# A change to a kernel

A Trainium2 kernel in raw Bass for eight cores. Each change is traced through the code before it is run; then its result is given, and at the end why.

## The inputs

The reference program's inputs, by name, type and shape, before any split over the cores:

~~~text
L0_attn_x: float32 [16, 256, 128]
L0_attn_in_proj_w: float32 [512, 128]
L0_attn_conv_w: float32 [256, 1, 4]
L0_attn_conv_b: float32 [256]
L0_attn_x_proj_w: float32 [40, 256]
L0_attn_dt_proj_w: float32 [256, 8]
L0_attn_dt_proj_b: float32 [256]
L0_attn_A_log: float32 [256, 16]
L0_attn_D: float32 [256]
L0_attn_out_proj_w: float32 [128, 256]
L0_attn_ln1_g: float32 [128]
L0_attn_ln1_b: float32 [128]
L0_attn_ln2_g: float32 [128]
L0_attn_ln2_b: float32 [128]
L0_attn_ffn_w1: float32 [512, 128]
L0_attn_ffn_b1: float32 [512]
L0_attn_ffn_w2: float32 [128, 512]
L0_attn_ffn_b2: float32 [128]
L0_ffn_Wg: float32 [8, 128, 512]
L0_ffn_Wu: float32 [8, 128, 512]
L0_ffn_Wd: float32 [8, 512, 128]
~~~

## The kernel

This version passes the check below. Parts that the changes do not touch are left out, as marked.

~~~python
from contextlib import ExitStack
import concourse.bass as bass
from concourse import mybir
F32 = mybir.dt.float32
F32R = mybir.dt.float32r
ALU = mybir.AluOpType
ACT = mybir.ActivationFunctionType
CORES = 8
P = 128
EPS = 1e-5
DMA = 16
TAPS = 4
NS = 16
PACK = {}
_at = 0
for _name, _n in (("g1", 1), ("b1", 1), ("g2", 1), ("b2", 1), ("conv_b", 2),
                  ("dt_b", 2), ("D", 2), ("ffn_b1", 4), ("A_log", 32)):
    PACK[_name] = (_at, _at + _n)
    _at += _n
PACKED = _at
PE_AT = {"sum_quad 0": 3.5, "sum_quad 1": 5.86, "sum_quad 2": 8.5, "sum_quad 3": 10.39, "out_proj": 11.14,
         "turn_h": 12.78, "ffn1 0": 13.001, "ffn1 1": 13.05, "ffn2 0": 13.13, "ffn1 2": 13.252,
         "ffn2 1": 13.253, "ffn1 3": 13.253, "ffn2 2": 13.752, "ffn2 3": 13.86,
         "turn_x": 15.2, "turn_y": 18.22}
DVE_AT = {"scan 0": -4.22, "read 0": -4.11, "scan 1": -3.11, "read 1": -2.11, "scan 2": -1.12, "scan 3": -0.7,
          "scan 4": -0.65, "read 2": -0.16, "read 3": 0.53, "read 4": 0.59, "scan 5": 1.19, "add_quad 0": 1.64,
          "scan 6": 1.74, "read 5": 1.74, "scan 7": 1.84, "read 6": 2.64, "scan 8": 2.74, "read 7": 2.95,
          "scan 9": 3.44, "scan 10": 3.63, "read 8": 3.64, "add_quad 1": 3.64, "read 9": 4.24, "read 10": 4.44,
          "scan 11": 4.84, "scan 12": 5.43, "read 11": 6.42, "scan 13": 6.52, "scan 14": 6.63, "read 12": 6.67,
          "add_quad 2": 6.73, "scan 15": 7.04, "read 13": 7.05, "read 14": 7.14, "read 15": 8.99,
          "add_quad 3": 8.991, "gate": 9.64, "norm2": 10.03, "norm2_end": 11.311, "norm3": 13.56,
          "norm3_end": 13.561, "split_x": 14.42, "norm4": 18.92, "norm4_end": 19.67}
ACT_AT = {"split_hi 5": 2.5, "split_hi 6": 3, "split_down 0": 8.36, "split_down 1": 9, "split_hi 7": 9.39,
          "split_down 2": 10, "split_down 3": 11.25, "split_down 4": 11.25, "turned_h": 12.25, "relu 0": 12.35,
          "relu 1": 12.59, "relu 2": 12.98, "relu 3": 13.001, "split_down 5": 13.5, "split_down 6": 14.25,
          "split_down 7": 14.5, "high_x": 14.78, "take_sum": 17.14}
POOL_AT = {"rsqrt 1 0": -0.89, "rsqrt 2 0": 4.11, "first 0": 5.5, "second 0": 7.25, "first 1": 9.11,
           "second 1": 11, "first 2": 14.5, "second 2": 15.74, "split_lo 5": 15.74, "first 3": 15.74,
           "split_lo 6": 15.74, "split_lo 7": 15.74, "split_down 0": 15.741, "residuals": 15.742,
           "rsqrt 1 1": 15.743, "split_down 1": 15.75, "split_down 2": 15.753, "split_down 3": 15.9,
           "split_down 4": 15.91, "rsqrt 2 1": 15.99, "split_down 5": 15.99, "split_down 6": 15.99,
           "split_down 7": 15.99}
def placed(table, start, end):
    for key in sorted((k for k, at in table.items() if start <= at < end), key=table.get):
        name, *numbers = key.split()
        yield name, [int(n) for n in numbers]
def build(nc, x, packed, conv_rows, win, xproj, dtproj, wout, w1, w2, ffn_b2, wg, wu, wd, bc_dram, out):
    NCH, L, DM = x.shape
    NE, _, FF = wg.shape
    NJ = L // P
    DI = win.shape[1] // 2
    NT = DI // P
    WIDE = NT * L
    FT = FF // P
    PAIRS = NE * FT // 2
    FFT = w1.shape[1] // P
    BC = 2 * NS
    XP = xproj.shape[1]
    LO = 64
    DA_RING, W_RING, H_RING, HC_RING, STAGE_RING, B_RING, C_RING = 14, 6, 3, 4, 3, 4, 4
    NQ = NS // 2
    NR = NS // 4
    TOTAL = NCH * NS
    SPLITS = range(PAIRS - 2, NCH * PAIRS - 2)
    assert DM == P and NT == 2 and NCH == 2 and NJ == 2 and WIDE == 512
    with ExitStack() as ctx:
        def sb(name, shape, dt=F32):
            return ctx.enter_context(nc.sbuf_tensor(name, shape, dt))
        def bank(name):
            return ctx.enter_context(nc.psum_tensor(name, [P, 512], F32))
        def sem(name):
            return ctx.enter_context(nc.semaphore(name))
        par = sb("par", [P, PACKED])
        a_neg = sb("a_neg", [P, NT, NS])
        win_sb = sb("win_sb", [P, 2 * DI])
        wconv = sb("wconv", [P, TAPS, DI])
        xproj_sb = sb("xproj_sb", [P, NT, XP])
        dtw = sb("dtw", [XP, DI])
        dtw_hi = sb("dtw_hi", [XP, DI], F32R)
        dtw_lo = sb("dtw_lo", [XP, DI], F32R)
        wout_sb = sb("wout_sb", [P, NT, DM])
        w1_sb = sb("w1_sb", [P, FFT * P])
        w2_sb = sb("w2_sb", [P, FFT, DM])
        b2_rows = sb("b2_rows", [P, DM])
        w_stage = sb("w_stage", [P, STAGE_RING, 2, FF])
        w_hi = sb("w_hi", [P, NE, 2, FF], F32R)
        w_lo = sb("w_lo", [P, NE, 2, FF], F32R)
        w_down = sb("w_down", [P, NE, FF])
        ident = sb("ident", [P, P])
        ident_r = sb("ident_r", [P, P], F32R)
        diag_d = sb("diag_d", [P, NT, P])
        idle = sb("idle", [P, 256], mybir.dt.bfloat16)
        pick = sb("pick", [XP, BC])
        pick_r = sb("pick_r", [XP, BC], F32R)
        minus_half = sb("minus_half", [P, NJ])
        xf = sb("xf", [P, NCH, NJ, DM])
        xb = sb("xb", [P, NCH, NJ, DM])
        xn = sb("xn", [P, NCH, NJ, DM])
        xnT = sb("xnT", [P, NCH, TAPS - 1 + L])
        xc = sb("xc", [P, NCH, WIDE])
        sz = sb("sz", [P, NCH, WIDE])
        bc = sb("bc", [XP, NCH, L], F32R)
        dt = sb("dt", [P, NCH, WIDE])
        u = sb("u", [P, NCH, WIDE])
        bc_raw = dtw[0:BC, :]
        b_rep = sb("b_rep", [P, B_RING, 2 * L])
        c_rep = sb("c_rep", [P, C_RING, 2 * L])
        with ExitStack() as scans_only:
            dA = scans_only.enter_context(nc.sbuf_tensor("dA", [P, DA_RING, NT, L], F32))
            w = scans_only.enter_context(nc.sbuf_tensor("w", [P, W_RING, WIDE], F32))
        wd_hi = sb("wd_hi", [P, NE, FF], F32R)
        wd_lo = sb("wd_lo", [P, NE, FF], F32R)
        hm_hi = sb("hm_hi", [P, 2, 2 * L], F32R)
        hm_lo = sb("hm_lo", [P, 2, 2 * L], F32R)
        assert 2 * NE * FF + 4 * 2 * L == (DA_RING + W_RING) * WIDE
        h = sb("h", [P, H_RING, WIDE])
        hc = sb("hc", [P, HC_RING, WIDE])
        conv_sb = hc[:, 0:2, :].rearrange("p a b -> p (a b)")
        y2 = win_sb
        x1 = sb("x1", [P, L])
        xs = dt[:, :, 0:L]
        hT = sb("hT", [P, L])
        fh = wconv
        x_hi = sb("x_hi", [P, NCH, L], F32R)
        x_lo = sb("x_lo", [P, NCH, L], F32R)
        sg = sb("sg", [P, 2, 2 * L])
        hm = sb("hm", [P, 2, 2 * L])
        yT = hT
        res = xn
        stats = sb("stats", [P, 4, NCH, NJ, 6])
        mv = sb("mv", [P, 4, NCH, NJ, 2])
        ve = sb("ve", [P, 4, NCH, NJ])
        rstd = sb("rstd", [P, 4, NCH, NJ])
        ps_g = [bank("ps_g0"), bank("ps_g1")]
        ps_u = [bank("ps_u0"), bank("ps_u1")]
        ps_m = bank("ps_m")
        ps_b = bank("ps_b")
        ps_c = bank("ps_c")
        ps_y = bank("ps_y")
        ps_cs = [ps_c, ps_b]
        ps_dt = [ps_y, ps_u[0]]
        par_loaded, conv_loaded, win_loaded = sem("par_loaded"), sem("conv_loaded"), sem("win_loaded")
        xproj_loaded, dtw_loaded, tailw_loaded, b2_loaded, xb_ready = sem("xproj_loaded"), sem("dtw_loaded"), sem("tailw_loaded"), sem("b2_loaded"), sem("xb_ready")
        x_loaded = [sem(f"x_loaded{c}") for c in range(NCH)]
        stage_loaded = [sem(f"stage_loaded{r}") for r in range(STAGE_RING)]
        wd_loaded = [sem(f"wd_loaded{e}") for e in range(NE)]
        bc_stored, stored = sem("bc_stored"), sem("stored")
        b_loaded = [sem(f"b_loaded{r}") for r in range(B_RING)]
        c_loaded = [sem(f"c_loaded{r}") for r in range(C_RING)]
        zeroed, ident_made, consts_made, pick_steps = sem("zeroed"), sem("ident_made"), sem("consts_made"), sem("pick_steps")
        a_exp, a_made, diag_made = sem("a_exp"), sem("a_made"), sem("diag_made")
        wconv_made, dtw_split = sem("wconv_made"), sem("dtw_split")
        w_hi_made, w_lo_made = sem("w_hi_made"), sem("w_lo_made")
        wd_hi_made, wd_lo_made = sem("wd_hi_made"), sem("wd_lo_made")
        ln_steps = [sem(f"ln_steps{k}") for k in range(4)]
        ln_var = [sem(f"ln_var{k}") for k in range(4)]
        ln_rstd = [sem(f"ln_rstd{k}") for k in range(4)]
        ln_done = [sem(f"ln_done{k}") for k in range(4)]
        turned = [sem(f"turned{k}") for k in range(4)]
        xnT_ready, conv_done, z_done, xc_ready, sz_ready = (
            sem("xnT_ready"), sem("conv_done"), sem("z_done"), sem("xc_ready"), sem("sz_ready"))
        xproj_done, bc_hi, bc_ready, dt_done = sem("xproj_done"), sem("bc_hi"), sem("bc_ready"), sem("dt_done")
        dt_ready, u_ready = sem("dt_ready"), sem("u_ready")
        b_spread, b_copied, bc_rows, c_spread = sem("b_spread"), sem("b_copied"), sem("bc_rows"), sem("c_spread")
        w_first, dA_ready, w_ready, scanned, read_out, y_summed, dx_added, first_added, second_added, quad_added = (
            sem("w_first"), sem("dA_ready"), sem("w_ready"), sem("scanned"), sem("read_out"), sem("y_summed"), sem("dx_added"),
            sem("first_added"), [sem("second_added_pool"), sem("second_added_dve")], sem("quad_added"))
        y2_ready, out_done, x1_ready, xs_ready, hT_ready, xs1_ready = (
            sem("y2_ready"), sem("out_done"), sem("x1_ready"), sem("xs_ready"), sem("hT_ready"), sem("xs1_ready"))
        ffn1_done, fh_ready, ffn2_done, x2_ready = sem("ffn1_done"), sem("fh_ready"), sem("ffn2_done"), sem("x2_ready")
        x_hi_ready, x_lo_ready = sem("x_hi_ready"), sem("x_lo_ready")
        gates_full, ups_full, silu_ready, hm_ready, hm_hi_ready, hm_lo_ready, down_done = (
            sem("gates_full"), sem("ups_full"), sem("silu_ready"), sem("hm_ready"), sem("hm_hi_ready"),
            sem("hm_lo_ready"), sem("down_done"))
        yT_ready, res_ready = sem("yT_ready"), sem("res_ready")
        def col(name, k=0):
            return par[:, PACK[name][0] + k:PACK[name][0] + k + 1]
        def tile(t):
            return slice(t * L, (t + 1) * L)
        def blk(j):
            return slice(j * P, (j + 1) * P)
        def split_turn(e):
            return (e - SPLITS.start // 2) % NE
        def slot(c, n):
            return hc[:, (n + c * (n // 4)) % HC_RING, :]
        def since(eng, s, value):
            if value > 0:
                eng.wait_ge(s, value)
        def twice(a):
            return a.unsqueeze(1).to_broadcast([P, NT, L])
        def both(a):
            return a.rearrange("p (t l) -> p t l", t=NT)
        block = ctx.enter_context(nc.Block())
        @block.sync
        def _(sp):
            def load_expert(e):
                since(sp, w_hi_made, e - STAGE_RING + 1)
                since(sp, w_lo_made, e - STAGE_RING + 1)
                slot = w_stage[:, e % STAGE_RING, :, :]
                done = stage_loaded[e % STAGE_RING]
                sp.dma_start(slot[:, 0, :], wg[e, :, :]).then_inc(done, DMA)
                sp.dma_start(slot[:, 1, :], wu[e, :, :]).then_inc(done, DMA)
            def load_down(e):
                sp.dma_start(w_down[:, e, :].rearrange("p (k d) -> p k d", d=DM),
                             wd[e, :, :].rearrange("(k p) d -> p k d", p=P)).then_inc(wd_loaded[e], DMA)
            def store_bc(c):
                sp.wait_ge(bc_rows, c + 1)
                sp.dma_start(bc_dram[c, :, :], bc_raw[:, :]).then_inc(bc_stored, DMA)
                sp.wait_ge(bc_stored, DMA * (c + 1))
            def load_b(c, q):
                g = c * NQ + q
                since(sp, w_ready, 2 * (g - B_RING) + 1)
                sp.dma_start(b_rep[:, g % B_RING, :].rearrange("p (i l) -> p i l", i=2),
                             bc_dram[c, 2 * q:2 * q + 2, :].unsqueeze(0).to_broadcast([P, 2, L])
                             ).then_inc(b_loaded[g % B_RING], DMA)
            def load_c(q):
                since(sp, read_out, NS + 2 * (q - C_RING + 1) if q >= C_RING else 0)
                sp.dma_start(c_rep[:, q % C_RING, :].rearrange("p (i l) -> p i l", i=2),
                             bc_dram[1, NS + 2 * q:NS + 2 * q + 2, :].unsqueeze(0).to_broadcast([P, 2, L])
                             ).then_inc(c_loaded[q % C_RING], DMA)
            def store(c):
                sp.wait_ge(res_ready, c + 1)
                sp.dma_start(out[c, :, :].rearrange("(j p) d -> p j d", p=P), res[:, c, :, :]).then_inc(stored, DMA)
            for c in range(NCH):
                sp.dma_start(xf[:, c, :, :], x[c, :, :].rearrange("(j p) d -> p j d", p=P)).then_inc(x_loaded[c], DMA)
                if c == 0:
                    sp.dma_start(win_sb[:, :], win).then_inc(win_loaded, DMA)
            sp.dma_start(xproj_sb[:, :, :], xproj.rearrange("(t p) n -> p t n", p=P)).then_inc(xproj_loaded, DMA)
            sp.dma_start(dtw[:, :], dtproj).then_inc(dtw_loaded, DMA)
            for e in range(STAGE_RING):
                load_expert(e)
            store_bc(0)
            for q in range(1, B_RING):
                load_b(0, q)
            for e in range(STAGE_RING, 6):
                load_expert(e)
            sp.dma_start(wout_sb[:, :, :], wout.rearrange("(t p) n -> p t n", p=P)).then_inc(tailw_loaded, DMA)
            sp.dma_start(w1_sb[:, :], w1).then_inc(tailw_loaded, DMA)
            sp.dma_start(w2_sb[:, :, :], w2.rearrange("(k p) n -> p k n", p=P)).then_inc(tailw_loaded, DMA)
            for q in range(B_RING, NQ):
                load_b(0, q)
            for e in range(NE):
                load_down(e)
            store_bc(1)
            for q in range(NQ):
                load_b(1, q)
                load_c(q)
                if q == NQ - 3:
                    load_expert(6)
                    load_expert(7)
            for c in range(NCH):
                store(c)
            sp.wait_ge(stored, DMA * NCH)
        @block.tensor
        def _(pe):
            mm = nc.tensor.matmul
            def turn(k, c, dst, src):
                for j in range(NJ):
                    last = nc.tensor.transpose(dst[:, blk(j)], src[:, blk(j)], ident[:, :])
                last.then_inc(turned[k], 1)
            def wake(times, dst):
                pe.wait_ge(zeroed, 1)
                for _ in range(times):
                    mm(dst[:, 0:256], idle[:, 0:P], idle[:, :], start=True, stop=True)
            def turn1(c):
                pe.wait_ge(ln_done[0], c + 1)
                pe.wait_ge(ident_made, 1)
                turn(0, c, ps_g[c], xn[:, c, :, :].rearrange("p j d -> p (j d)"))
            def conv(c, t):
                if t == 0:
                    pe.wait_ge(xnT_ready, c + 1)
                since(pe, xc_ready, NT * (c - 1) + t + 1)
                for k in range(TAPS):
                    pe.wait_ge(wconv_made, k + 1)
                    last = mm(ps_u[t][:, 0:L], wconv[:, k, blk(t)], xnT[:, c, k:k + L],
                              start=(k == 0), stop=(k == TAPS - 1))
                last.then_inc(conv_done, 1)
            def z(c):
                pe.wait_ge(xnT_ready, c + 1)
                pe.wait_ge(win_loaded, DMA)
                for t in range(NT):
                    last = mm(ps_g[c][:, tile(t)], win_sb[:, DI + t * P:DI + (t + 1) * P],
                              xnT[:, c, TAPS - 1:], start=True, stop=True)
                last.then_inc(z_done, 1)
            def x_proj(c):
                pe.wait_ge(xc_ready, NT * (c + 1))
                pe.wait_ge(xproj_loaded, DMA)
                since(pe, bc_ready, c)
                for t in range(NT):
                    last = mm(ps_m[0:XP, 0:L], xproj_sb[:, t, :], xc[:, c, tile(t)], start=(t == 0), stop=(t == NT - 1))
                last.then_inc(xproj_done, 1)
            def dt_proj(c):
                pe.wait_ge(bc_ready, c + 1)
                pe.wait_ge(dtw_split, 2)
                since(pe, xc_ready, NT * NCH * c)
                for t in range(NT):
                    mm(ps_dt[c][:, tile(t)], dtw_hi[:, blk(t)], bc[:, c, :], start=True, stop=False)
                    last = mm(ps_dt[c][:, tile(t)], dtw_lo[:, blk(t)], bc[:, c, :], start=False, stop=True)
                last.then_inc(dt_done, 1)
            def spread(dst, c, n0, s):
                for i in range(2):
                    last = mm(dst[:, tile(i)], pick_r[:, n0 + i:n0 + i + 1].to_broadcast([XP, P]), bc[:, c, :],
                              start=True, stop=True)
                last.then_inc(s, 1)
            def spread_b():
                pe.wait_ge(bc_ready, 1)
                spread(ps_b, 0, 0, b_spread)
            def spread_c(q):
                pe.wait_ge(bc_ready, 1)
                if q == 1:
                    pe.wait_ge(w_first, 1)
                since(pe, read_out, 2 * (q - 1))
                spread(ps_cs[q % 2], 0, NS + 2 * q, c_spread)
            def sum_y(q):
                if q == 0:
                    pe.wait_ge(dt_ready, NT)
                    pe.wait_ge(diag_made, NT)
                    for t in range(NT):
                        mm(ps_y[:, tile(t)], diag_d[:, t, :], xc[:, 0, tile(t)], start=(t == 0), stop=False)
                for n in (2 * q, 2 * q + 1):
                    pe.wait_ge(read_out, n + 1)
                    mm(ps_y[:, :], ident[:, :], slot(0, n), start=False, stop=n == NS - 1).then_inc(y_summed, 1)
            def sum_quad(r):
                if r == 0:
                    pe.wait_ge(y2_ready, 1)
                pe.wait_ge(quad_added, r + 1)
                mm(ps_y[:, :], ident[:, :], slot(1, 4 * r), start=(r == 0), stop=(r == NR - 1)).then_inc(y_summed, 1)
            def add_in(a, dst):
                for j in range(NJ):
                    mm(dst[:, blk(j)], ident[:, :], a[:, j, :], start=(j == 0), stop=False)
            def out_proj(c, dst):
                if c == 0:
                    add_in(xf[:, c, :, :], dst)
                pe.wait_ge(y2_ready, c + 1)
                pe.wait_ge(tailw_loaded, 3 * DMA)
                for j in range(NJ):
                    for t in range(NT):
                        last = mm(dst[:, blk(j)], y2[:, t * L + j * P:t * L + (j + 1) * P], wout_sb[:, t, :],
                                  start=(c == 1 and j == 0 and t == 0), stop=(j == NJ - 1 and t == NT - 1))
                last.then_inc(out_done, 1)
            def turn23(k, c, dst):
                pe.wait_ge(ln_done[k], c + 1)
                turn(k, c, dst, xn[:, c, :, :].rearrange("p j d -> p (j d)"))
            def ffn1(c, f, dst):
                if f == 0:
                    pe.wait_ge(hT_ready, c + 1)
                mm(dst[:, 0:L], w1_sb[:, blk(f)], hT[:, :], start=True, stop=True).then_inc(ffn1_done, 1)
            def ffn2(c, f, dst):
                pe.wait_ge(fh_ready, FFT * c + f + 1)
                for j in range(NJ):
                    last = mm(dst[:, blk(j)], fh[:, f, blk(j)], w2_sb[:, f, :], start=(c == 1 and f == 0 and j == 0),
                              stop=(f == FFT - 1 and j == NJ - 1))
                if f == FFT - 1:
                    last.then_inc(ffn2_done, 1)
            def up(c, p):
# ... lines 356 to 358 left out
                if p == 0:
                    pe.wait_ge(x_hi_ready, c + 1)
                since(pe, hm_ready, g - 1)
                for part, dst, s in ((0, ps_g[p % 2], gates_full), (1, ps_u[p % 2], ups_full)):
                    for i in range(2):
# ... lines 364 to 370 left out
            def down(c, p):
                g, (e, half) = c * PAIRS + p, divmod(p, 2)
                acc = ps_m[:, 0:L]
                if p == 0:
                    if c == 0:
                        pe.wait_ge(bc_ready, NCH)
                    since(pe, yT_ready, c)
                    pe.wait_ge(consts_made, 3)
                    mm(acc, ident_r[:, :], x_hi[:, c, :], start=True, stop=False)
                    mm(acc, ident_r[:, :], x_lo[:, c, :], start=False, stop=False)
                split = g in SPLITS
                if split:
                    pe.wait_ge(hm_lo_ready, g - SPLITS.start + 1)
                    pe.wait_ge(wd_lo_made, split_turn(e) + 1)
                else:
                    pe.wait_ge(hm_ready, g + 1)
                    pe.wait_ge(wd_loaded[e], DMA)
                for i in range(2):
                    f, t, stop = blk(2 * half + i), tile(i), g in (PAIRS - 1, SPLITS.stop - 1) and i == 1
                    if split:
                        mm(acc, wd_hi[:, e, f], hm_hi[:, p % 2, t], start=False, stop=False)
                        mm(acc, wd_hi[:, e, f], hm_lo[:, p % 2, t], start=False, stop=False)
                        last = mm(acc, wd_lo[:, e, f], hm_hi[:, p % 2, t], start=False, stop=stop)
                    else:
                        last = mm(acc, w_down[:, e, f], hm[:, p % 2, t], start=False, stop=stop)
                last.then_inc(down_done, 1)
            def down_turned(p, dst):
                if p == PAIRS - 2:
                    pe.wait_ge(res_ready, 1)
                pe.wait_ge(hm_ready, PAIRS + p + 1)
                e, half = divmod(p, 2)
                pe.wait_ge(wd_loaded[e], DMA)
                for i in range(2):
                    for j in range(NJ):
                        last = mm(dst[:, blk(j)], hm[:, p % 2, i * L + j * P:i * L + (j + 1) * P],
                                  w_down[:, e, blk(2 * half + i)], start=(p == PAIRS - 2 and i == 0 and j == 0),
                                  stop=(p == PAIRS - 1 and i == 1 and j == NJ - 1))
                last.then_inc(down_done, 1)
            def add_turned(dst):
                pe.wait_ge(yT_ready, NCH)
                for j in range(NJ):
                    mm(dst[:, blk(j)], yT[:, blk(j)], ident[:, :], start=False, stop=False)
            def turn4(c, dst):
                pe.wait_ge(yT_ready, c + 1)
                turn(3, c, dst, yT)
            def front(c):
                for t in range(NT):
                    conv(c, t)
            wake(22, ps_b)
            turn1(0)
            wake(6, ps_b)
            front(0)
            turn1(1)
            x_proj(0)
            dt_proj(0)
            spread_b()
            spread_c(0)
            front(1)
            z(0)
            z(1)
            spread_c(1)
            for q in range(NQ):
                sum_y(q)
                if q + 2 < NQ:
                    spread_c(q + 2)
                if q == 2:
                    x_proj(1)
                if q == 3:
                    dt_proj(1)
            out_proj(0, ps_g[0])
            pe.wait_ge(bc_rows, NCH)
            wake(24, ps_m)
            pe.wait_ge(dt_ready, NT * NCH)
            turn23(1, 0, ps_u[0])
            pe.wait_ge(xs_ready, 1)
            add_in(xs[:, 0, :].rearrange("p (j d) -> p j d", d=DM), ps_g[0])
            wake(3, ps_m)
            for f, dst in enumerate((ps_g[1], ps_u[1], ps_m)):
                ffn1(0, f, dst)
            ffn2(0, 0, ps_g[0])
            ffn1(0, FFT - 1, ps_u[0])
            for f in range(1, FFT):
                ffn2(0, f, ps_g[0])
            wake(20, ps_m)
            turn23(2, 0, ps_g[1])
            wake(7, ps_m)
            def beside(start, end):
                for name, (i, *_) in ((name, numbers or [0]) for name, numbers in placed(PE_AT, start, end)):
                    if name == "sum_quad":
                        sum_quad(i)
                    if name == "out_proj":
                        out_proj(1, ps_b)
                    if name == "turn_h":
                        turn23(1, 1, ps_c)
                    if name == "ffn1":
                        ffn1(1, i, (ps_y, ps_b)[i % 2])
                    if name == "ffn2":
                        ffn2(1, i, ps_c)
                    if name == "turn_x":
                        turn23(2, 1, ps_y)
                    if name == "turn_y":
                        turn4(0, ps_b)
            for g in range(NCH * PAIRS):
                up(*divmod(g, PAIRS))
                beside(g, g + 0.5)
                if 2 <= g < SPLITS.stop + 2:
                    down(*divmod(g - 2, PAIRS))
                beside(g + 0.5, g + 1)
            down_turned(PAIRS - 2, ps_b)
            add_turned(ps_b)
            down_turned(PAIRS - 1, ps_b)
        @block.scalar
        def _(act):
            fn = nc.scalar.activation
            def evac1(c):
                act.wait_ge(turned[0], c + 1)
                act.wait_ge(par_loaded, DMA)
                fn(xnT[:, c, TAPS - 1:], ps_g[c][:, 0:L], ACT.Identity, scale=col("g1"), bias=col("b1")).then_inc(xnT_ready, 1)
            def silu_x(c, t):
                act.wait_ge(conv_done, NT * c + t + 1)
                fn(xc[:, c, tile(t)], ps_u[t][:, 0:L], ACT.Silu, bias=col("conv_b", t)).then_inc(xc_ready, 1)
            def silu_z(c):
                act.wait_ge(z_done, c + 1)
                fn(sz[:, c, :], ps_g[c][:, :], ACT.Silu).then_inc(sz_ready, 1)
            def softplus(c):
                nc.scalar.preload_act_table_set("softplus")
                act.wait_ge(dt_done, c + 1)
                for t in range(NT):
                    fn(dt[:, c, tile(t)], ps_dt[c][:, tile(t)], ACT.Softplus, bias=col("dt_b", t)).then_inc(dt_ready, 1)
                nc.scalar.preload_act_table_set("exp_and_others")
            def exps(c, n):
                g = c * NS + n
                act.wait_ge(dt_ready, NT * (c + 1))
                if n == 0 and c == 0:
                    act.wait_ge(a_made, 1)
                    act.wait_ge(zeroed, 3)
                since(act, scanned, g - DA_RING + 1)
                for t in range(NT):
                    last = fn(dA[:, g % DA_RING, t, 1:L], dt[:, c, t * L + 1:(t + 1) * L], ACT.Exp,
                              scale=a_neg[:, t, n:n + 1])
                last.then_inc(dA_ready, 1)
            def copy_b():
                act.wait_ge(b_spread, 1)
                fn(b_rep[:, 0, L:2 * L], ps_b[:, L:2 * L], ACT.Copy).then_inc(b_copied, 1)
            def take_bc(c):
                act.wait_ge(bc_ready, c + 1)
                since(act, bc_stored, DMA * c)
                fn(bc_raw[:, :], ps_m[0:BC, 0:L], ACT.Copy).then_inc(bc_rows, 1)
            def evac2(c, src):
                act.wait_ge(turned[1], c + 1)
                fn(hT[:, :], src[:, 0:L], ACT.Identity, scale=col("g2"), bias=col("b2")).then_inc(hT_ready, 1)
            def relu(c, f, src):
                act.wait_ge(ffn1_done, FFT * c + f + 1)
                since(act, ffn2_done, c)
                fn(fh[:, f, :], src[:, 0:L], ACT.Relu, bias=col("ffn_b1", f)).then_inc(fh_ready, 1)
            def split_x(c, src):
                act.wait_ge(turned[2], c + 1)
                fn(x_hi[:, c, :], src[:, 0:L], ACT.Copy).then_inc(x_hi_ready, 1)
            def split_hi(e):
                act.wait_ge(stage_loaded[e % STAGE_RING], 2 * DMA * (e // STAGE_RING + 1))
                fn(w_hi[:, e, :, :], w_stage[:, e % STAGE_RING, :, :], ACT.Copy).then_inc(w_hi_made, 1)
            def split_down(k):
                e = (SPLITS.start // 2 + k) % NE
                act.wait_ge(scanned, TOTAL)
                act.wait_ge(wd_loaded[e], DMA)
                fn(wd_hi[:, e, :], w_down[:, e, :], ACT.Copy).then_inc(wd_hi_made, 1)
            def silu(c, p):
                g = c * PAIRS + p
                act.wait_ge(gates_full, g + 1)
                since(act, hm_ready, g - 1)
                fn(sg[:, p % 2, :], ps_g[p % 2][:, :], ACT.Silu).then_inc(silu_ready, 1)
            def hm_high(g):
                act.wait_ge(hm_ready, g + 1)
                if g - 2 in SPLITS:
                    act.wait_ge(down_done, g - 1)
                    act.wait_ge(hm_lo_ready, g - 1 - SPLITS.start)
                fn(hm_hi[:, g % 2, :], hm[:, g % 2, :], ACT.Copy).then_inc(hm_hi_ready, 1)
            def take_sum(c):
                act.wait_ge(down_done, (PAIRS, SPLITS.stop)[c])
                since(act, turned[3], c)
                fn(yT[:, :], ps_m[:, 0:L], ACT.Copy).then_inc(yT_ready, 1)
            act.dma_start(par[:, :], packed).then_inc(par_loaded, DMA)
# ... lines 553 to 564 left out
            copy_b()
            for n in range(NS):
                exps(0, n)
                if n == 9:
# ... lines 569 to 577 left out
            for e in range(3, 5):
                split_hi(e)
            for n in range(NS):
                exps(1, n)
            nc.scalar.preload_act_table_set("silu_and_others")
# ... lines 583 to 602 left out
        def _(dve):
            tt, ts, stt = nc.vector.tensor_tensor, nc.vector.tensor_scalar, nc.vector.scalar_tensor_tensor
            def ln_stats(k, c, src):
                for j in range(NJ):
                    last = nc.vector.bn_stats(stats[:, k, c, j, :], src[:, blk(j)])
                last.then_inc(ln_steps[k], 1)
                dve.wait_ge(ln_steps[k], 2 * c + 1)
                for j in range(NJ):
                    last = nc.vector.bn_aggr(mv[:, k, c, j, :], stats[:, k, c, j, :])
                last.then_inc(ln_steps[k], 1)
                dve.wait_ge(ln_steps[k], 2 * c + 2)
                ts(ve[:, k, c, :], mv[:, k, c, :, 1], EPS, None, ALU.add).then_inc(ln_var[k], 1)
            def ln_norm(k, c, dst, src):
                dve.wait_ge(ln_rstd[k], c + 1)
                for j in range(NJ):
                    last = ts(dst[:, j, :], src[:, blk(j)], mv[:, k, c, j, 0:1], rstd[:, k, c, j:j + 1],
                              ALU.subtract, ALU.mult)
                return last
            def flat(c):
                return xf[:, c, :, :].rearrange("p j d -> p (j d)")
            def norm1(c):
                dve.wait_ge(x_loaded[c], DMA)
                ln_stats(0, c, flat(c))
            def evac1(c):
                dve.wait_ge(turned[0], c + 1)
                dve.wait_ge(par_loaded, DMA)
                ts(xnT[:, c, TAPS - 1:], ps_g[c][:, 0:L], col("g1"), col("b1"), ALU.mult, ALU.add).then_inc(xnT_ready, 1)
            def norm1_end(c):
                ln_norm(0, c, xn[:, c, :, :], flat(c)).then_inc(ln_done[0], 1)
            def scale_taps():
                dve.wait_ge(win_loaded, DMA)
                dve.wait_ge(conv_loaded, DMA)
                for k in range(TAPS):
                    tt(wconv[:, k, :], win_sb[:, 0:DI], conv_sb[:, k * DI:(k + 1) * DI], ALU.mult).then_inc(wconv_made, 1)
            def split_dtw():
                dve.wait_ge(dtw_loaded, DMA)
                nc.vector.tensor_copy(dtw_hi[:, :], dtw[:, :]).then_inc(dtw_split, 1)
                dve.wait_ge(dtw_split, 1)
                tt(dtw_lo[:, :], dtw[:, :], dtw_hi[:, :].bitcast(F32), ALU.subtract).then_inc(dtw_split, 1)
            def split_bc(c):
                dve.wait_ge(xproj_done, c + 1)
                nc.vector.tensor_copy(bc[:, c, :], ps_m[0:XP, 0:L]).then_inc(bc_hi, 1)
                dve.wait_ge(bc_hi, c + 1)
                tt(bc[LO:XP, c, :], ps_m[LO:XP, 0:L], bc[LO:XP, c, :].bitcast(F32), ALU.subtract).then_inc(bc_ready, 1)
            def dt_x(c):
                dve.wait_ge(dt_ready, NT * (c + 1))
                tt(u[:, c, :], dt[:, c, :], xc[:, c, :], ALU.mult).then_inc(u_ready, 1)
            def dbx():
                dve.wait_ge(u_ready, 1)
                dve.wait_ge(b_spread, 1)
                dve.wait_ge(b_copied, 1)
                tt(both(w[:, 0, :]), both(u[:, 0, :]), twice(ps_b[:, 0:L]), ALU.mult).then_inc(w_first, 1)
            def scan(c, n):
                g = c * NS + n
                dve.wait_ge(dA_ready, g + 1)
                dve.wait_ge(*((w_ready, g) if g else (w_first, 1)))
                since(dve, read_out, g - H_RING + 1)
                nc.vector.tensor_tensor_scan(h[:, g % H_RING, :], dA[:, g % DA_RING, :, :].rearrange("p t l -> p (t l)"),
                                             w[:, g % W_RING, :], 0.0, ALU.mult, ALU.add).then_inc(scanned, 1)
            def read(c, n):
                g = c * NS + n
                dve.wait_ge(scanned, g + 1)
                q = n // 2
                if c == 0:
                    dve.wait_ge(c_spread, q + 1)
                    c_pair = ps_cs[q % 2]
                else:
                    dve.wait_ge(c_loaded[q % C_RING], DMA * (q // C_RING + 1))
                    c_pair = c_rep[:, q % C_RING, :]
                r, i = divmod(n, 4)
                if c == 0 or r == 0:
                    since(dve, y_summed, g - HC_RING + 1)
                elif i == 0:
                    dve.wait_ge(first_added, r)
                elif i == 1:
                    dve.wait_ge(quad_added, r)
                elif i == 2:
                    dve.wait_ge(second_added[0], r)
                else:
                    dve.wait_ge(y_summed, NS + r)
                tt(both(slot(c, n)), both(h[:, g % H_RING, :]), twice(c_pair[:, tile(n % 2)]), ALU.mult).then_inc(read_out, 1)
            def scans(c, q):
                scan(c, 2 * q)
                scan(c, 2 * q + 1)
            def reads(c, q):
                read(c, 2 * q)
                read(c, 2 * q + 1)
            def add_quad(r):
                dve.wait_ge(first_added, r + 1)
                if r == NR - 1:
                    dve.wait_ge(read_out, TOTAL)
                    tt(slot(1, 4 * r + 2), slot(1, 4 * r + 2), slot(1, 4 * r + 3), ALU.add).then_inc(second_added[1], 1)
                    dve.wait_ge(second_added[1], 1)
                else:
                    dve.wait_ge(second_added[0], r + 1)
                tt(slot(1, 4 * r), slot(1, 4 * r), slot(1, 4 * r + 2), ALU.add).then_inc(quad_added, 1)
            def gate(c):
                dve.wait_ge(y_summed, NS + c * NR)
                dve.wait_ge(sz_ready, c + 1)
                since(dve, out_done, c)
                if c:
                    for t in range(NT):
                        stt(y2[:, tile(t)], xc[:, c, tile(t)], col("D", t), ps_y[:, tile(t)], ALU.mult, ALU.add).then_inc(dx_added, 1)
                    dve.wait_ge(dx_added, NT)
                tt(y2[:, :], y2[:, :] if c else ps_y[:, :], sz[:, c, :], ALU.mult).then_inc(y2_ready, 1)
            def norm2(c, src):
                dve.wait_ge(out_done, c + 1)
                if c:
                    tt(x1[:, :], flat(c), src[:, 0:L], ALU.add).then_inc(x1_ready, 1)
                    dve.wait_ge(x1_ready, 1)
                    src = x1
                ln_stats(1, c, src)
            def norm2_end(c, src):
                dve.wait_ge(turned[0], c + 1)
                ln_norm(1, c, xn[:, c, :, :], src).then_inc(ln_done[1], 1)
            def residuals(src):
                dve.wait_ge(xb_ready, 1)
                tt(xs[:, 0, :], xb[:, 0, :, :].rearrange("p j d -> p (j d)"), src[:, 0:L], ALU.add).then_inc(xs_ready, 1)
            def norm3(c, src):
                dve.wait_ge(ffn2_done, c + 1)
                if c:
                    dve.wait_ge(xs1_ready, 1)
                    tt(x1[:, :], xs[:, c, :], src[:, 0:L], ALU.add).then_inc(x2_ready, 1)
                    dve.wait_ge(x2_ready, 1)
                    src = x1
                ln_stats(2, c, src)
            def norm3_end(c, src):
                dve.wait_ge(turned[1], c + 1)
                ln_norm(2, c, xn[:, c, :, :], src).then_inc(ln_done[2], 1)
            def evac2(c, src):
                dve.wait_ge(turned[1], c + 1)
                ts(hT[:, :], src[:, 0:L], col("g2"), col("b2"), ALU.mult, ALU.add).then_inc(hT_ready, 1)
            def relu(c, f, src):
                dve.wait_ge(ffn1_done, FFT * c + f + 1)
                ts(fh[:, f, :], src[:, 0:L], col("ffn_b1", f), 0.0, ALU.add, ALU.max).then_inc(fh_ready, 1)
            def split_hi(e):
                dve.wait_ge(stage_loaded[e % STAGE_RING], 2 * DMA * (e // STAGE_RING + 1))
                nc.vector.tensor_copy(w_hi[:, e, :, :], w_stage[:, e % STAGE_RING, :, :]).then_inc(w_hi_made, 1)
            def high_x(c, src):
                dve.wait_ge(turned[2], c + 1)
                nc.vector.tensor_copy(x_hi[:, c, :], src[:, 0:L]).then_inc(x_hi_ready, 1)
            def split_x(c, src):
                dve.wait_ge(x_hi_ready, c + 1)
                tt(x_lo[:, c, :], src[:, 0:L], x_hi[:, c, :].bitcast(F32), ALU.subtract).then_inc(x_lo_ready, 1)
            def times(c, p):
                g = c * PAIRS + p
                dve.wait_ge(silu_ready, g + 1)
                dve.wait_ge(ups_full, g + 1)
                if g - 2 in SPLITS:
                    dve.wait_ge(hm_lo_ready, g - 1 - SPLITS.start)
                else:
                    since(dve, down_done, g - 1)
                tt(hm[:, p % 2, :], sg[:, p % 2, :], ps_u[p % 2][:, :], ALU.mult).then_inc(hm_ready, 1)
            def hm_low(g):
                dve.wait_ge(hm_hi_ready, g - SPLITS.start + 1)
                if g - 2 in SPLITS:
                    dve.wait_ge(down_done, g - 1)
                tt(hm_lo[:, g % 2, :], hm[:, g % 2, :], hm_hi[:, g % 2, :].bitcast(F32), ALU.subtract).then_inc(hm_lo_ready, 1)
            def norm4(c, src):
                if c == 0:
                    dve.wait_ge(turned[3], 1)
                else:
                    dve.wait_ge(down_done, NCH * PAIRS)
                ln_stats(3, c, src[:, 0:L])
            def norm4_end(c, src):
                ln_norm(3, c, res[:, c, :, :], src[:, 0:L]).then_inc(res_ready, 1)
# ... lines 769 to 789 left out
            dbx()
            for q in range(NQ):
                scans(0, q)
                reads(0, q)
# ... lines 794 to 847 left out
        def _(pool):
            tt = nc.gpsimd.tensor_tensor
            def rsqrt(k, c):
                pool.wait_ge(ln_var[k], c + 1)
                tt(rstd[:, k, c, :], ve[:, k, c, :], minus_half[:, :], ALU.pow).then_inc(ln_rstd[k], 1)
            def dbx(c, n):
                g = c * NS + n
                pool.wait_ge(u_ready, c + 1)
                q = c * NQ + n // 2
                if q == 0:
                    pool.wait_ge(b_copied, 1)
                else:
                    pool.wait_ge(b_loaded[q % B_RING], DMA * (q // B_RING + (q % B_RING > 0)))
                since(pool, scanned, g - W_RING + 1)
                tt(both(w[:, g % W_RING, :]), both(u[:, c, :]), twice(b_rep[:, q % B_RING, tile(n % 2)]),
                   ALU.mult).then_inc(w_ready, 1)
            def add(r, first, s):
                n = 4 * r + first
                pool.wait_ge(read_out, NS + n + 2)
                tt(slot(1, n), slot(1, n), slot(1, n + 1), ALU.add).then_inc(s, 1)
            def add_bias():
                pool.wait_ge(b2_loaded, DMA)
                for c in range(NCH):
                    pool.wait_ge(x_loaded[c], DMA)
                    tt(xb[:, c, :, :], xf[:, c, :, :], b2_rows[:, :].unsqueeze(1).to_broadcast([P, NJ, DM]),
                       ALU.add).then_inc(xb_ready, 1)
            def residuals():
                pool.wait_ge(xb_ready, NCH)
                pool.wait_ge(x1_ready, 1)
                tt(xs[:, 1, :], x1[:, :], xb[:, 1, :, :].rearrange("p j d -> p (j d)"), ALU.add).then_inc(xs1_ready, 1)
            def split_lo(e):
                pool.wait_ge(w_hi_made, e + 1)
                tt(w_lo[:, e, :, :], w_stage[:, e % STAGE_RING, :, :], w_hi[:, e, :, :].bitcast(F32),
                   ALU.subtract).then_inc(w_lo_made, 1)
            def split_down(k):
                e = (SPLITS.start // 2 + k) % NE
                pool.wait_ge(wd_hi_made, k + 1)
                tt(wd_lo[:, e, :], w_down[:, e, :], wd_hi[:, e, :].bitcast(F32), ALU.subtract).then_inc(wd_lo_made, 1)
# ... lines 886 to 902 left out
            for e in range(3):
                split_lo(e)
            for n in range(1, NS):
                dbx(0, n)
            for e in range(3, 5):
                split_lo(e)
            for n in range(-1, NS):
                if n >= 0:
                    dbx(1, n)
# ... lines 912 to 926 left out
def kernel(L0_attn_x, L0_attn_in_proj_w, L0_attn_conv_w, L0_attn_conv_b, L0_attn_x_proj_w, L0_attn_dt_proj_w,
# ... lines 928 to 933 left out
    def channels(a, tail=1):
        a = np.asarray(a).reshape(-1, P, tail)
        return a.transpose(1, 0, 2).reshape(P, -1)
    parts = {
        "g1": channels(L0_attn_ln1_g), "b1": channels(L0_attn_ln1_b),
        "g2": channels(L0_attn_ln2_g), "b2": channels(L0_attn_ln2_b),
        "conv_b": channels(L0_attn_conv_b), "dt_b": channels(L0_attn_dt_proj_b), "D": channels(L0_attn_D),
        "ffn_b1": channels(L0_attn_ffn_b1), "A_log": channels(L0_attn_A_log, NS),
    }
    xp = np.asarray(L0_attn_x_proj_w)
# ... lines 944 to 966 left out
    args = {k: nc.dram_tensor(k, v.shape, mybir.dt.from_np(v.dtype), kind="ExternalInput").ap()
            for k, v in in_maps[0].items()}
    out = nc.dram_tensor("out", in_maps[0]["x"].shape, F32, kind="ExternalOutput").ap()
    bc_dram = nc.dram_tensor("bc_dram", (per, 2 * NS, x.shape[1]), F32).ap()
    build(nc, **args, bc_dram=bc_dram, out=out)
    r = run_bass_kernel_spmd(nc, in_maps, core_ids=list(range(CORES)))
    return np.concatenate([r.results[i]["out"] for i in range(CORES)], axis=0)
~~~

## The check

Each version is built for the chip and then run in the instruction-level simulator with its race detector on. The run must end, and the outputs must be finite and agree with the reference within bounds. A version can fail by a data race, a semaphore race, a deadlock, NaN or inf, wrong values, a read of memory that it has not written, or a refusal by the build. The simulator fills memory that was never written with NaN and refuses most reads of bytes that still belong to an earlier tile.

## Change 1, to the kernel above

~~~diff
--- before.py
+++ after.py
@@ -18,7 +18,8 @@
     PACK[_name] = (_at, _at + _n)
     _at += _n
 PACKED = _at
-PE_AT = {"sum_quad 0": 3.5, "sum_quad 1": 5.86, "sum_quad 2": 8.5, "sum_quad 3": 10.39, "out_proj": 11.14,
+PE_AT = {"spread_c 2": 0.1, "spread_c 3": 1.5, "spread_c 4": 2.6, "spread_c 5": 3.7, "spread_c 6": 5.1,
+         "spread_c 7": 7.1, "sum_quad 0": 3.5, "sum_quad 1": 5.86, "sum_quad 2": 8.5, "sum_quad 3": 10.39, "out_proj": 11.14,
          "turn_h": 12.78, "ffn1 0": 13.001, "ffn1 1": 13.05, "ffn2 0": 13.13, "ffn1 2": 13.252,
          "ffn2 1": 13.253, "ffn1 3": 13.253, "ffn2 2": 13.752, "ffn2 3": 13.86,
          "turn_x": 15.2, "turn_y": 18.22}
@@ -57,7 +58,7 @@
     BC = 2 * NS
     XP = xproj.shape[1]
     LO = 64
-    DA_RING, W_RING, H_RING, HC_RING, STAGE_RING, B_RING, C_RING = 14, 6, 3, 4, 3, 4, 4
+    DA_RING, W_RING, H_RING, HC_RING, STAGE_RING, B_RING = 14, 6, 3, 4, 3, 4
     NQ = NS // 2
     NR = NS // 4
     TOTAL = NCH * NS
@@ -104,7 +105,6 @@
         u = sb("u", [P, NCH, WIDE])
         bc_raw = dtw[0:BC, :]
         b_rep = sb("b_rep", [P, B_RING, 2 * L])
-        c_rep = sb("c_rep", [P, C_RING, 2 * L])
         with ExitStack() as scans_only:
             dA = scans_only.enter_context(nc.sbuf_tensor("dA", [P, DA_RING, NT, L], F32))
             w = scans_only.enter_context(nc.sbuf_tensor("w", [P, W_RING, WIDE], F32))
@@ -146,7 +146,6 @@
         wd_loaded = [sem(f"wd_loaded{e}") for e in range(NE)]
         bc_stored, stored = sem("bc_stored"), sem("stored")
         b_loaded = [sem(f"b_loaded{r}") for r in range(B_RING)]
-        c_loaded = [sem(f"c_loaded{r}") for r in range(C_RING)]
         zeroed, ident_made, consts_made, pick_steps = sem("zeroed"), sem("ident_made"), sem("consts_made"), sem("pick_steps")
         a_exp, a_made, diag_made = sem("a_exp"), sem("a_made"), sem("diag_made")
         wconv_made, dtw_split = sem("wconv_made"), sem("dtw_split")
@@ -213,11 +212,6 @@
                 sp.dma_start(b_rep[:, g % B_RING, :].rearrange("p (i l) -> p i l", i=2),
                              bc_dram[c, 2 * q:2 * q + 2, :].unsqueeze(0).to_broadcast([P, 2, L])
                              ).then_inc(b_loaded[g % B_RING], DMA)
-            def load_c(q):
-                since(sp, read_out, NS + 2 * (q - C_RING + 1) if q >= C_RING else 0)
-                sp.dma_start(c_rep[:, q % C_RING, :].rearrange("p (i l) -> p i l", i=2),
-                             bc_dram[1, NS + 2 * q:NS + 2 * q + 2, :].unsqueeze(0).to_broadcast([P, 2, L])
-                             ).then_inc(c_loaded[q % C_RING], DMA)
             def store(c):
                 sp.wait_ge(res_ready, c + 1)
                 sp.dma_start(out[c, :, :].rearrange("(j p) d -> p j d", p=P), res[:, c, :, :]).then_inc(stored, DMA)
@@ -244,7 +238,6 @@
             store_bc(1)
             for q in range(NQ):
                 load_b(1, q)
-                load_c(q)
                 if q == NQ - 3:
                     load_expert(6)
                     load_expert(7)
@@ -305,12 +298,13 @@
             def spread_b():
                 pe.wait_ge(bc_ready, 1)
                 spread(ps_b, 0, 0, b_spread)
-            def spread_c(q):
-                pe.wait_ge(bc_ready, 1)
-                if q == 1:
+            def spread_c(c, q):
+                g = c * NQ + q
+                pe.wait_ge(bc_ready, c + 1)
+                if g == 1:
                     pe.wait_ge(w_first, 1)
-                since(pe, read_out, 2 * (q - 1))
-                spread(ps_cs[q % 2], 0, NS + 2 * q, c_spread)
+                since(pe, read_out, 2 * (g - 1))
+                spread(ps_cs[q % 2], c, NS + 2 * q, c_spread)
             def sum_y(q):
                 if q == 0:
                     pe.wait_ge(dt_ready, NT)
@@ -424,21 +418,23 @@
             x_proj(0)
             dt_proj(0)
             spread_b()
-            spread_c(0)
+            spread_c(0, 0)
             front(1)
             z(0)
             z(1)
-            spread_c(1)
+            spread_c(0, 1)
             for q in range(NQ):
                 sum_y(q)
                 if q + 2 < NQ:
-                    spread_c(q + 2)
+                    spread_c(0, q + 2)
                 if q == 2:
                     x_proj(1)
                 if q == 3:
                     dt_proj(1)
             out_proj(0, ps_g[0])
             pe.wait_ge(bc_rows, NCH)
+            spread_c(1, 0)
+            spread_c(1, 1)
             wake(24, ps_m)
             pe.wait_ge(dt_ready, NT * NCH)
             turn23(1, 0, ps_u[0])
@@ -458,6 +454,8 @@
                 for name, (i, *_) in ((name, numbers or [0]) for name, numbers in placed(PE_AT, start, end)):
                     if name == "sum_quad":
                         sum_quad(i)
+                    if name == "spread_c":
+                        spread_c(1, i)
                     if name == "out_proj":
                         out_proj(1, ps_b)
                     if name == "turn_h":
@@ -663,12 +661,8 @@
                 g = c * NS + n
                 dve.wait_ge(scanned, g + 1)
                 q = n // 2
-                if c == 0:
-                    dve.wait_ge(c_spread, q + 1)
-                    c_pair = ps_cs[q % 2]
-                else:
-                    dve.wait_ge(c_loaded[q % C_RING], DMA * (q // C_RING + 1))
-                    c_pair = c_rep[:, q % C_RING, :]
+                dve.wait_ge(c_spread, c * NQ + q + 1)
+                c_pair = ps_cs[q % 2]
                 r, i = divmod(n, 4)
                 if c == 0 or r == 0:
                     since(dve, y_summed, g - HC_RING + 1)
~~~

### Trace

1. The diff in order.
 - PE_AT gains "spread_c 2" to "spread_c 7" at 0.1, 1.5, 2.6, 3.7, 5.1 and 7.1.
 - C_RING, c_rep (4 × 2 × 256 × 4 B = 8 KiB per partition), c_loaded and load_c go, and so does load_c's call in the SP loop.
 - spread_c takes (c, q), with g = c * NQ + q. It touches bc[:, c, :], ps_cs = [ps_c, ps_b], bc_ready, read_out and c_spread.
 - The chunk-0 calls become spread_c(0, …). spread_c(1, 0) and spread_c(1, 1) are added after `pe.wait_ge(bc_rows, NCH)`.
 - beside gets a branch for the new name.
 - The DVE's read uses c_spread and ps_cs[q % 2] for both chunks.

2. Names and table lookup. `placed` splits "spread_c 2" into the name and [2], so `(i, *_)` gives i = 2 and the branch calls spread_c(1, 2). Each new time falls in one half-interval: 0.1 in [0, 0.5), 1.5 in [1.5, 2), 2.6 in [2.5, 3), 3.7 in [3.5, 4), 5.1 in [5, 5.5), 7.1 in [7, 7.5). With spread_c(1, 0) and spread_c(1, 1), every q from 0 to 7 is issued once, in rising order. The printed code has no remaining use of C_RING, c_rep or c_loaded.

3. Who writes the new operand's bytes? spread reads bc[:, 1, :]. split_bc(1) fills all XP rows with the rounded copy, rewrites rows 64 onward with the residual, and only then increments bc_ready to 2. `pe.wait_ge(bc_ready, c + 1)` asks for 2. The columns NS + 2q + i of pick_r run from 16 to 31, which is within BC = 32. Later printed code does not rewrite bc[:, 1, :]. The value is hi plus lo gathered by the pick column, as for chunk 0, so precision is that of the existing route.

4. Legality. The read takes h from SBUF and c_pair from PSUM: one PSUM tensor input on VectorE, with output in SBUF. The Trainium skill's PSUM page allows VectorE one PSUM input. The slice `c_pair[:, tile(n % 2)]` is 256 fp32 of a 512-column bank. Each spread matmul writes 256 columns. The second one's start clears the bank's bits but not its data, and neither half accumulates afterwards.

5. Are overwrites ordered? For q = 0 of chunk 1, g = 8 and PE waits for read_out ≥ 14. ps_c last held chunk 0's pair 6 (n = 12, 13), whose reads bring the count to 14. For g = 9, read_out ≥ 16 covers n = 14, 15 from ps_b. For g = 10, read_out ≥ 18 covers chunk 1's n = 0, 1 before ps_c is rewritten. For g = 12, 22 covers n = 4, 5; for g = 15, 28 covers n = 10, 11 in ps_b. The increments sit on the read instructions themselves, so the wait means completion. Each overwrite is closed by `since(pe, read_out, 2 * (g - 1))`.

6. Is a read ordered behind its spread? read(1, 0) waits for c_spread ≥ 9, the ninth increment, made by the last matmul of spread_c(1, 0). Read 4 needs 11 and read 14 needs 16. Only PE increments c_spread, in program order, and the TensorE page says matmuls complete in that order. One increment source leaves no ambiguous count.

7. Other users of ps_b and ps_c. Between the chunk-1 spreads, wake uses ps_m, the chunk-0 FFN uses ps_g, ps_u and ps_m, up uses ps_g and ps_u, down uses ps_m and sum_quad uses ps_y. The next use of ps_b is out_proj at 11.14, which waits for y2_ready = 2; gate(1) makes that after y_summed = 20, hence after all reads. turn_h at 12.78 takes ps_c later still, behind ln_done. The DVE may read one bank while PE writes the other, which is no collision.

8. Could the new PE waits lock against the DVE's order?
 - spread 2 (0.1) needs read 1 (-2.11); read 4 (0.59) needs spread 2.
 - spread 3 (1.5) needs read 3 (0.53); read 6 (2.64) follows.
 - spread 4 (2.6) needs read 5 (1.74); read 8 (3.64) follows.
 - spread 5 (3.7) needs read 7 (2.95). Read 7 waits for y_summed ≥ 17, which is sum_quad 0 at 3.5. In [3.5, 4) the sort puts 3.5 ahead of 3.7, so that chain resolves.
 - spread 6 (5.1) needs read 9 (4.24), and sum_quad 1 at 5.86 frees read 11 (6.42).
 - spread 7 (7.1) needs read 11; read 14 (7.14) needs spread 7.

9. The tightest is read 14. PE reaches 7.1 after up(7), which waits for hm_ready ≥ 6, that is times(5). Does the DVE issue times(5) before 7.14? Its loop is left out. In the passing version, read 7 at 2.95 depends on sum_quad 0 after down(1), which needs hm_ready ≥ 2. So the second half of interval 2 already follows times(1). A loop of uniform form then has times(5) done by the end of interval 6, before 7.14. If times(6) or times(7) also precede read 14, their up(6) and up(7) precede 7.1 on PE. No cycle appears.

10. The first two spreads. PE reaches them after out_proj(0), which waits for y2_ready = 1, and after bc_rows = 2. Could read 0 at -4.11 stand before gate(0) on the DVE? That would be a cycle, but the DVE lines that place the negative times are left out. PE's own waits are met early: sum_y(7) has already waited for read_out = 16, and bc_rows = 2 was needed by the old store_bc(1) route as well. These spreads stand before turn23(1, 0), so a read ahead of norm2_end(0) is served.

11. Waits that left with load_c. SP no longer waits for read_out. load_b keeps its w_ready wait, load_expert its w_hi_made and w_lo_made waits, and store its res_ready wait. store_bc(1) still waits for bc_stored before load_b(1, 0). The reads' c_loaded wait guarded c_rep only. In read, the waits protecting hc slots (first_added, quad_added, second_added, y_summed) are untouched. Memory shrinks, and the dA/w overlay keeps its asserted size.

12. Weighing. Data, banks, counts and operands close on printed lines. The residual risk is the left-out DVE placement around gate(0) and the times order, which could only produce a deadlock. The riskiest new access is the spread over ps_c or ps_b beneath chunk-1 reads, closed by `since(pe, read_out, 2 * (g - 1))` and `dve.wait_ge(c_spread, c * NQ + q + 1)`. The forecast is a pass.

Verdict before the run: it passes the check (chance of passing: 84 in 100).

### Result

The version passed the check. It also gave the right result on a Trainium2 chip.

## Why change 1 passed

A near version failed with a data race:

~~~text
PsumBankConflict: PSUM bank conflict (core 0): PE WRITE(ps_b) and the earlier DVE READ(ps_b) both use PSUM bank 5, partitions 0-31, and nothing orders them: the earlier instruction is DVE instruction #34 and engine PE is only synchronized with DVE instructions through #30.
Prior Instruction I-1595 : DVE TensorTensor wait:S[b_copied]>=1 out=[dt.float32@w_set:[[3072, 128], [1, 512]]] in=[dt.float32@u_set:[[1024, 128], [1, 512]], dt.float32@ps_b_set:[[512, 128], [0, 2], [1, 256]]] op=AluOpType.mult  update:S[w_first]++1
[cut]
~~~

From that version to this one:

~~~diff
--- before.py
+++ after.py
@@ -303,5 +303,5 @@
                 pe.wait_ge(bc_ready, c + 1)
                 if g == 1:
-                    pe.wait_ge(b_copied, 1)
+                    pe.wait_ge(w_first, 1)
                 since(pe, read_out, 2 * (g - 1))
                 spread(ps_cs[q % 2], c, NS + 2 * q, c_spread)
~~~

The place that the near version broke is the reuse of ps_b after `spread_b`. `spread_b` fills ps_b; ScalarE's `copy_b` reads its second half and VectorE's `dbx` reads `ps_b[:, 0:L]`. Then `spread_c(0, 1)` (g = 1) overwrites ps_b through `ps_cs[q % 2]`. There `since(pe, read_out, 2 * (g - 1))` has value 0 and does nothing, so `if g == 1:` with `pe.wait_ge(w_first, 1)` alone orders the write. `dbx` raises `w_first` on completion, and first waits for `b_copied`, so this one wait covers both readers.

The near version waited for `b_copied`, which orders PE only behind ScalarE. The message names PE WRITE(ps_b) against I-1595, the TensorTensor that updates `w_first`; PE was synchronized with DVE only through #30, not #34. The deciding rule comes from the code and the message: PE must wait on a count that follows the last reader. The PSUM skill page adds that a TensorE write beside a VectorE read of one bank and quadrant raises an error on the chip; no chip run of the near version is shown.

From g = 8 the `read_out` values 14 to 28 cover each bank's previous pair, and `c_spread` orders every read behind its spread.

The trace in hindsight. The forecast was right. Steps 5 and 6 decided chunk 1, and their counts recount correctly. Step 5's "Each overwrite is closed by `since(pe, read_out, 2 * (g - 1))`" holds for the chunk-1 spreads that it lists but is false as a statement about every spread: for g = 1 the value is 0 and `since` issues no wait; `w_first` closes that overwrite. Step 12 repeats that line as the closing one and the trace never tests the rewritten guard `if g == 1:`, the place where the near version raced. Steps 9 and 10 rested on left-out DVE placement, step 9 partly on a guess of a uniform loop; the pass settles both doubts for deadlock. Step 3's gather of hi plus lo rested on left-out `pick` lines; the pass bears it out.

To carry over. When a PSUM bank is handed from one use to another and its ring wait works out to zero on the first reuse, list every engine that reads the earlier contents and check that the writer waits on a count that follows them all.
